# A change to a kernel

A Trainium2 kernel in raw Bass. Each change is traced through the code before it is run; then its result is given, and at the end why.

## The inputs

From the reference program:

~~~python
kernel_name = 'mk_cond_resid_d4_seqx_r8_8c8696'
~~~

The reference program's inputs, by name, type and shape:

~~~text
x: float32 [8, 256, 128]
cond_8: float32 [8, 8]
L0_cond_weight: float32 [8, 128, 128]
L0_cond_mask: float32 [128, 128]
L0_cond_bias: float32 [128]
L1_cond_W_base: float32 [128, 128]
L1_cond_b_base: float32 [128]
L1_cond_As: float32 [8, 16, 128]
L1_cond_Bs: float32 [8, 128, 16]
L2_cond_skill_gate: float32 [8, 128, 512]
L2_cond_skill_up: float32 [8, 128, 512]
L2_cond_skill_down: float32 [8, 512, 128]
L2_cond_shared_gate: float32 [128, 512]
L2_cond_shared_up: float32 [128, 512]
L2_cond_shared_down: float32 [512, 128]
L3_cond_W_up: float32 [8, 256, 128]
L3_cond_b_up: float32 [8, 256]
L3_cond_W_gate: float32 [8, 256, 128]
L3_cond_b_gate: float32 [8, 256]
L3_cond_W_down: float32 [8, 128, 256]
L3_cond_b_down: float32 [8, 128]
~~~

## The kernel

This version passes the check below.

~~~python
from contextlib import ExitStack
import numpy as np
import concourse.bass as bass
from concourse import mybir
F32 = mybir.dt.float32
F32R = mybir.dt.float32r
I32 = mybir.dt.int32
ALU = mybir.AluOpType
ACT = mybir.ActivationFunctionType
AX_X = mybir.AxisListType.X
P = 128
B, S, D = 8, 256, 128
E = 8
RANK = 16
LORA_SCALE = 32.0 / RANK
I_MOE = 512
H_L3 = 256
TOKENS = B * S
PAIR = 2 * S
PAIRS = B // 2
SLAB = 3 * 256
SLAB_GU = 512
HALVES = I_MOE // 256
SLABS_EXPERTS = E * HALVES
SLABS_L3 = E
SHARED_AT = (SLABS_EXPERTS + SLABS_L3) * SLAB
SLABS = SLABS_EXPERTS + SLABS_L3 + HALVES
MOE_LAYER_SCALE = 1.0 / 12
TBLK = D // RANK
UNITS_SHARED = PAIRS * 4
UNITS_ROUTED = B * 4
PREPS = UNITS_ROUTED + B
R0 = UNITS_SHARED
T0 = UNITS_SHARED + UNITS_ROUTED
W_SLOTS = 4
H_SLOTS = 4
DOWN_LAG = 3
ACC_AT = 2
ACC_BIAS = 2
WARM_UP = 6
GU_DVE = 256
GU_DVE_L3 = 128
DVE_ROUNDS = 3
POOL_SUMS = range(2, 4)
OUT_GROUPS = ((0, 1), (1, 2), (4, 5), (2, 3), (3, 4), (5, 6), (6, 7), (7, 8))
DMA = 16
C_BLOCK = 0
C_DELTA = C_BLOCK + E
C_RANK = C_DELTA + RANK
C_IDENT = C_RANK + E
C_COLS = C_IDENT + P
def build(nc, xT, cond, consts, w_l0, lin, vecs, slabs, outT):
    with ExitStack() as ctx:
        def sb(name, shape, dt=F32):
            return ctx.enter_context(nc.sbuf_tensor(name, shape, dt))
        def bank(name):
            return ctx.enter_context(nc.psum_tensor(name, [P, 512], F32))
        def sem(name):
            return ctx.enter_context(nc.semaphore(name))
        w_all = sb("w_all", [P, SLABS * SLAB])
        x_in = sb("x_in", [P, TOKENS])
        cond_sb = sb("cond_sb", [P, B, E])
        const_sb = sb("const_sb", [P, C_COLS])
        w_l0_sb = sb("w_l0_sb", [P, TBLK, P])
        lin_sb = sb("lin_sb", [P, 4, P])
        vec_sb = sb("vec_sb", [P, 2 + 5 * E])
        block_of = const_sb[:, C_BLOCK:C_BLOCK + E]
        delta = const_sb[:, C_DELTA:C_DELTA + RANK]
        rank_e = const_sb[:, C_RANK:C_RANK + E]
        ident = const_sb[:, C_IDENT:C_IDENT + P]
        mask, lora_a, lora_bT, w_baseT = (lin_sb[:, k, :] for k in range(4))
        bias_l0, bias_l1 = vec_sb[:, 0:1], vec_sb[:, 1:2]
        bias_l3 = vec_sb[:, 2:].rearrange("p (k e) -> p k e", e=E)
        cond_blk = sb("cond_blk", [P, B, E])
        cond_row = sb("cond_row", [P, B])
        cond_scaled = sb("cond_scaled", [P, B])
        y_diag = sb("y_diag", [P, B, RANK])
        lora_bw = sb("lora_bw", [P, B, P])
        base_i = sb("base_i", [P, P])
        w0_b = sb("w0_b", [P, B, P])
        r1_b = sb("r1_b", [P, B, P])
        m_b = sb("m_b", [P, B, P])
        c_b = sb("c_b", [P, B])
        x_res = sb("x_res", [P, TOKENS])
        x_hi = sb("x_hi", [P, TOKENS], F32R)
        x_lo = sb("x_lo", [P, TOKENS], F32R)
        top1 = sb("top1", [P, B])
        shifted = sb("shifted", [P, B, E])
        expd = sb("expd", [P, B, E])
        exp_sum = sb("exp_sum", [P, B])
        probs = sb("probs", [P, B, E])
        hit = sb("hit", [P, 2, B, E])
        key = sb("key", [P, B, E])
        first = sb("first", [P, 2, B])
        one_hot = sb("one_hot", [P, 2, B, E])
        rest = sb("rest", [P, B, E])
        top2 = sb("top2", [P, B])
        picked = sb("picked", [P, 2, B, E])
        w_pick = sb("w_pick", [P, 2, B])
        w_sum = sb("w_sum", [P, B])
        w_norm = sb("w_norm", [P, 2, B])
        w_part = sb("w_part", [P, 2, B])
        w_route = sb("w_route", [P, 2 * B])
        slab_at = sb("slab_at", [1, PREPS], I32)
        bias_prod = sb("bias_prod", [P, 5, B, E])
        bias_b = sb("bias_b", [P, 5, B])
        sh_hi = sb("sh_hi", [P, HALVES * SLAB], F32R)
        sh_lo = sb("sh_lo", [P, HALVES * SLAB], F32R)
        w_hi = sb("w_hi", [P, W_SLOTS, SLAB], F32R)
        w_lo = sb("w_lo", [P, W_SLOTS, SLAB], F32R)
        h_act = sb("h_act", [P, 2, 512])
        h_full = sb("h_full", [P, H_SLOTS, 512])
        h_hi = sb("h_hi", [P, H_SLOTS, 512], F32R)
        h_lo = sb("h_lo", [P, H_SLOTS, 512], F32R)
        zeros = sb("zeros", [P, S])
        silu_first = sb("silu_first", [P, 1])
        gate_ps = [bank("gate0"), bank("gate1")]
        up_ps = [bank("up0"), bank("up1")]
        acc_ps = ctx.enter_context(nc.psum_tensor("acc", [P, 2 * 512], F32))
        spare = [bank("spare0"), bank("spare1")]
        last_gate = [gate_ps[1][:, 0:S], gate_ps[0][:, 0:S]]
        last_up = [up_ps[1][:, 0:S], spare[1][:, 0:S]]
        m_banks = [gate_ps[0], up_ps[0], gate_ps[1], up_ps[1]]
        c_banks = [acc_ps[:, 0:512], acc_ps[:, 512:1024]]
        d_small, d_vecs, d_lin, d_w_l0, d_x, d_shared, d_experts, d_l3 = (
            sem(n) for n in ("d_small", "d_vecs", "d_lin", "d_w_l0", "d_x", "d_shared", "d_experts", "d_l3"))
        d_out = sem("d_out")
        dve_step, zeros_ready = sem("dve_step"), sem("zeros_ready")
        scaled_ready, bias_prod_ready = sem("scaled_ready"), sem("bias_prod_ready")
        y_ready, bw_ready = sem("y_ready"), sem("bw_ready")
        w0_sum, lora_sum = sem("w0_sum"), sem("lora_sum")
        w0_ready, r1_ready = sem("w0_ready"), sem("r1_ready")
        m_sum, m_ready = sem("m_sum"), sem("m_ready")
        c_sum = sem("c_sum")
        x2_sum, x2_ready, x2_hi, x2_lo = sem("x2_sum"), sem("x2_ready"), sem("x2_hi"), sem("x2_lo")
        shift_ready, exp_ready, table_ready = sem("shift_ready"), sem("exp_ready"), sem("table_ready")
        sh_hi_ready, sh_lo_ready = sem("sh_hi_ready"), sem("sh_lo_ready")
        gate_ready, up_ready = sem("gate_ready"), sem("up_ready")
        act_done, prod_done = sem("act_done"), sem("prod_done")
        h_hi_done, h_lo_done = sem("h_hi_done"), sem("h_lo_done")
        down_done = sem("down_done")
        acc_read = sem("acc_read")
        gu_hi_done, gu_lo_done, gu_lo2_done = sem("gu_hi_done"), sem("gu_lo_done"), sem("gu_lo2_done")
        wd_hi_done, wd_lo_done = sem("wd_hi_done"), sem("wd_lo_done")
        biased, summed = sem("biased"), sem("summed")
        x3_hi, x3_lo = sem("x3_hi"), sem("x3_lo")
        block = ctx.enter_context(nc.Block())
        def acc(group, n):
            return acc_ps[:, bass.ds((group % 2) * 512, n)]
        def l3_acc(t):
            return (acc(0, S), acc(1, S), spare[0][:, 0:S])[t % 3]
        def slab_of(engine, q):
            return engine.value_load(slab_at[0:1, bass.ds(q, 1)], min_val=0, max_val=SHARED_AT - SLAB)
        def rows(ap, b):
            return ap.unsqueeze(1).to_broadcast([P, b, ap.shape[-1]])
        @block.sync
        def _(sp):
            sp.dma_start(cond_sb[:, :, :], cond.unsqueeze(0).to_broadcast([P, B, E])).then_inc(d_small, DMA)
            sp.dma_start(const_sb[:, :], consts).then_inc(d_small, DMA)
            sp.dma_start(lin_sb[:, :, :], lin).then_inc(d_lin, DMA)
            sp.dma_start(x_in[:, :], xT).then_inc(d_x, DMA)
            sp.dma_start(w_all[:, SHARED_AT:], slabs[:, SHARED_AT:]).then_inc(d_shared, DMA)
            for e in range(E):
                at = slice(e * HALVES * SLAB, (e + 1) * HALVES * SLAB)
                sp.dma_start(w_all[:, at], slabs[:, at]).then_inc(d_experts, DMA)
            for e in range(0, E, 2):
                at = slice((SLABS_EXPERTS + e) * SLAB, (SLABS_EXPERTS + e + 2) * SLAB)
                sp.dma_start(w_all[:, at], slabs[:, at]).then_inc(d_l3, DMA)
            for first_b, after_b in OUT_GROUPS:
                last_b = after_b - 1
                if last_b in POOL_SUMS:
                    sp.wait_ge(summed, last_b - POOL_SUMS[0] + 1)
                else:
                    sp.wait_ge(acc_read, ACC_BIAS + PAIRS + B + last_b + 1)
                at = slice(first_b * S, after_b * S)
                sp.dma_start(outT[:, at], x_in[:, at]).then_inc(d_out, DMA)
            sp.wait_ge(d_out, len(OUT_GROUPS) * DMA)
        @block.tensor
        def _(pe):
            def mm(out, lhsT, rhs, start, stop):
                return nc.tensor.matmul(out, lhsT, rhs, start=start, stop=stop)
            def split_product(out, a_hi, a_lo, b_hi, b_lo, start=True, stop=True):
                mm(out, a_hi, b_hi, start, False)
                mm(out, a_hi, b_lo, False, False)
                return mm(out, a_lo, b_hi, False, stop)
            pe.wait_ge(zeros_ready, 1)
            for _ in range(WARM_UP):
                mm(acc_ps[:, 0:S], zeros[:, 0:P], zeros[:], True, True)
            pe.wait_ge(y_ready, 1)
            pe.wait_ge(d_w_l0, DMA)
            for k in range(2):
                for i in range(4):
                    last = mm(spare[k][:, i * P:(i + 1) * P], w_l0_sb[:, 4 * k + i, :],
                              y_diag[:].rearrange("p b t -> p (b t)"), True, True)
                last.then_inc(w0_sum, 1)
                pe.wait_ge(bw_ready, k + 1)
                mm(gate_ps[k][:], lora_a, lora_bw[:, 4 * k:4 * k + 4, :].rearrange("p b o -> p (b o)"),
                   True, True).then_inc(lora_sum, 1)
            pe.wait_ge(d_vecs, DMA)
            def bias_and_matrix(k):
                pe.wait_ge(r1_ready, k + 1)
                for b in range(4 * k, 4 * k + 4):
                    last = mm(c_banks[k][:, b % 4:b % 4 + 1], r1_b[:, b, :], bias_l0, True, True)
                last.then_inc(c_sum, 1)
                pe.wait_ge(w0_ready, 2)
                for b in range(4 * k, 4 * k + 4):
                    at = (b % 2) * P
                    last = mm(m_banks[b // 2][:, at:at + P], w0_b[:, b, :], r1_b[:, b, :], True, True)
                    if b % 2 == 1:
                        last.then_inc(m_sum, 1)
            bias_and_matrix(0)
            pe.wait_ge(d_x, DMA)
            def x2(p):
                pe.wait_ge(m_ready, p + 1)
                if p >= 2:
                    pe.wait_ge(x2_ready, p - 1)
                for k in range(2):
                    b = 2 * p + k
                    last = mm(spare[p % 2][:, k * S:(k + 1) * S], m_b[:, b, :],
                              x_in[:, b * S:(b + 1) * S], True, True)
                last.then_inc(x2_sum, 1)
            def banks_free(u, first_use):
                if not first_use:
                    pe.wait_ge(act_done, u - 1 if not isinstance(u, int) or u <= T0 + 1 else T0 + 2 * (u - 1 - T0))
                    pe.wait_ge(prod_done, u - 1)
            def shared_up(p, c, first_use=False):
                u = 4 * p + c
                banks_free(u, first_use)
                at = (c // 2) * SLAB + (c % 2) * P
                tok = bass.ds(p * PAIR, PAIR)
                for out, off, done in ((gate_ps[c % 2], 0, gate_ready), (up_ps[c % 2], 256, up_ready)):
                    w = slice(at + off, at + off + P)
                    split_product(out[:], sh_hi[:, w], sh_lo[:, w], x_hi[:, tok], x_lo[:, tok]).then_inc(done, 1)
            def hidden_split(u):
                pe.wait_ge(h_hi_done, u + 1)
                pe.wait_ge(h_lo_done, u + 1)
            def acc_bank_free(group):
                pe.wait_ge(acc_read, group + 1)
            def shared_down(p, c):
                u = 4 * p + c
                hidden_split(u)
                if c == 0:
                    acc_bank_free(p)
                at = (c // 2) * SLAB + SLAB_GU + (c % 2) * P
                w = slice(at, at + P)
                split_product(acc(p, 512), sh_hi[:, w], sh_lo[:, w], h_hi[:, c, :], h_lo[:, c, :],
                              c == 0, c == 3).then_inc(down_done, 1)
            def slab_up(u, q, slot, b):
                banks_free(u, False)
                pe.wait_ge(gu_hi_done, q + 1)
                pe.wait_ge(gu_lo_done, q + 1)
                pe.wait_ge(gu_lo2_done, q + 1)
                tok = bass.ds(b * S, S)
                for out, off, done in ((gate_ps[slot % 2], 0, gate_ready), (up_ps[slot % 2], 256, up_ready)):
                    for c in range(2):
                        w = slice(off + c * P, off + (c + 1) * P)
                        last = split_product(out[:, c * S:(c + 1) * S], w_hi[:, slot, w], w_lo[:, slot, w],
                                             x_hi[:, tok], x_lo[:, tok])
                    last.then_inc(done, 1)
            def slab_down(u, q, slot, out, start, stop):
                hidden_split(u)
                pe.wait_ge(wd_hi_done, q + 1)
                pe.wait_ge(wd_lo_done, q + 1)
                for c in range(2):
                    w = slice(SLAB_GU + c * P, SLAB_GU + (c + 1) * P)
                    h = slice(c * S, (c + 1) * S)
                    last = split_product(out, w_hi[:, slot, w], w_lo[:, slot, w],
                                         h_hi[:, slot, h], h_lo[:, slot, h],
                                         start and c == 0, stop and c == 1)
                last.then_inc(down_done, 1)
            def routed_down(b, j):
                if j == 0:
                    acc_bank_free(PAIRS + b)
                slab_down(R0 + 4 * b + j, 4 * b + j, j, acc(b, S), j == 0, j == 3)
            x2(0)
            bias_and_matrix(1)
            pe.wait_ge(x2_hi, 1)
            pe.wait_ge(x2_lo, 1)
            for c in range(4):
                pe.wait_ge(sh_hi_ready, c // 2 + 1)
                pe.wait_ge(sh_lo_ready, c // 2 + 1)
                if c < 2:
                    pe.wait_ge(m_ready, 2 * (c + 1))
                shared_up(0, c, first_use=c < 2)
                if c + 1 < PAIRS:
                    x2(c + 1)
                if c >= DOWN_LAG:
                    shared_down(0, c - DOWN_LAG)
            with pe.Fori(1, PAIRS) as p:
                pe.wait_ge(x2_hi, p + 1)
                pe.wait_ge(x2_lo, p + 1)
                for c in range(4):
                    shared_up(p, c)
                    shared_down(p if c >= DOWN_LAG else p - 1, (c - DOWN_LAG) % 4)
            for j in range(4):
                slab_up(R0 + j, j, j, 0)
                if j < DOWN_LAG:
                    shared_down(PAIRS - 1, 4 + j - DOWN_LAG)
                else:
                    routed_down(0, j - DOWN_LAG)
            with pe.Fori(1, B) as b:
                for j in range(4):
                    slab_up(R0 + 4 * b + j, 4 * b + j, j, b)
                    routed_down(b if j >= DOWN_LAG else b - 1, (j - DOWN_LAG) % 4)
            def l3_down(t):
                if t < 2:
                    acc_bank_free(PAIRS + B + t)
                elif t >= 3:
                    pe.wait_ge(acc_read, ACC_BIAS + PAIRS + B + t - 2)
                slab_down(T0 + t, UNITS_ROUTED + t, t % 4, l3_acc(t), True, True)
            def last_gate_up():
                t = B - 1
                q = UNITS_ROUTED + t
                banks_free(T0 + t, False)
                pe.wait_ge(gu_hi_done, q + 1)
                pe.wait_ge(gu_lo_done, q + 1)
                pe.wait_ge(gu_lo2_done, q + 1)
                tok = slice(t * S, (t + 1) * S)
                for c in range(2):
                    if c == 1:
                        pe.wait_ge(act_done, T0 + 2 * t)
                    for out, off, done in ((last_gate[c], 0, gate_ready), (last_up[c], 256, up_ready)):
                        w = slice(off + c * P, off + (c + 1) * P)
                        split_product(out, w_hi[:, t % 4, w], w_lo[:, t % 4, w],
                                      x_hi[:, tok], x_lo[:, tok]).then_inc(done, 1)
            def last_down():
                t = B - 1
                pe.wait_ge(acc_read, ACC_BIAS + PAIRS + B + t - 2)
                pe.wait_ge(wd_hi_done, PREPS)
                pe.wait_ge(wd_lo_done, PREPS)
                for c in range(2):
                    pe.wait_ge(h_hi_done, T0 + t + 1 + c)
                    pe.wait_ge(h_lo_done, T0 + t + 1 + c)
                    w = slice(SLAB_GU + c * P, SLAB_GU + (c + 1) * P)
                    h = slice(c * S, (c + 1) * S)
                    last = split_product(l3_acc(t), w_hi[:, t % 4, w], w_lo[:, t % 4, w],
                                         h_hi[:, t % 4, h], h_lo[:, t % 4, h], c == 0, c == 1)
                last.then_inc(down_done, 1)
            for t in range(B):
                pe.wait_ge(x3_hi, t + 1)
                pe.wait_ge(x3_lo, t + 1)
                if t == B - 1:
                    last_gate_up()
                else:
                    slab_up(T0 + t, UNITS_ROUTED + t, t % 4, t)
                if t < DOWN_LAG:
                    routed_down(B - 1, 4 + t - DOWN_LAG)
                else:
                    l3_down(t - DOWN_LAG)
            for t in range(B - DOWN_LAG, B - 1):
                l3_down(t)
            last_down()
        @block.scalar
        def _(act):
            act.dma_start(w_l0_sb[:, :, :], w_l0).then_inc(d_w_l0, DMA)
            act.dma_start(vec_sb[:, :], vecs).then_inc(d_vecs, DMA)
            act.wait_ge(shift_ready, 1)
            nc.scalar.activation(expd[:], shifted[:], ACT.Exp).then_inc(exp_ready, 1)
            act.wait_ge(d_shared, DMA)
            for k in range(HALVES):
                at = slice(k * SLAB, (k + 1) * SLAB)
                nc.scalar.activation(sh_hi[:, at], w_all[:, SHARED_AT + k * SLAB:SHARED_AT + (k + 1) * SLAB],
                                     ACT.Copy).then_inc(sh_hi_ready, 1)
            def x2(p):
                act.wait_ge(x2_sum, p + 1)
                act.wait_ge(acc_read, p // 2 + 1)
                for b in (2 * p, 2 * p + 1):
                    last = nc.scalar.activation(x_res[:, b * S:(b + 1) * S],
                                                spare[p % 2][:, (b % 2) * S:(b % 2 + 1) * S],
                                                ACT.Identity, bias=c_b[:, b:b + 1])
                last.then_inc(x2_ready, 1)
                act.wait_ge(x2_ready, p + 1)
                at = slice(p * PAIR, (p + 1) * PAIR)
                nc.scalar.activation(x_hi[:, at], x_res[:, at], ACT.Copy).then_inc(x2_hi, 1)
            x2(0)
            def gelu(u, k):
                act.wait_ge(gate_ready, u + 1)
                if not (isinstance(u, int) and u < 2):
                    act.wait_ge(prod_done, u - 1)
                nc.scalar.activation(h_act[:, k, :], gate_ps[k][:], ACT.Gelu_apprx_tanh).then_inc(act_done, 1)
            def round_h(u, slot):
                act.wait_ge(prod_done, u + 1)
                if not (isinstance(u, int) and u < H_SLOTS):
                    act.wait_ge(down_done, u + 1 - H_SLOTS)
                nc.scalar.activation(h_hi[:, slot, :], h_full[:, slot, :], ACT.Copy).then_inc(h_hi_done, 1)
            def round_gate_up(q):
                slot = q % 4 if isinstance(q, int) else q[1]
                q = q if isinstance(q, int) else q[0]
                at = act.value_load(slab_at[0:1, bass.ds(q, 1)], min_val=0, max_val=SHARED_AT - SLAB)
                if not (isinstance(q, int) and q < 4):
                    act.wait_ge(up_ready, q + R0 - 3)
                nc.scalar.activation(w_hi[:, slot, 0:SLAB_GU], w_all[:, bass.ds(at, SLAB_GU)],
                                     ACT.Copy).then_inc(gu_hi_done, 1)
            def round_down(q):
                slot = q % 4 if isinstance(q, int) else q[1]
                q = q if isinstance(q, int) else q[0]
                at = act.value_load(slab_at[0:1, bass.ds(q, 1)], min_val=0, max_val=SHARED_AT - SLAB)
                if not (isinstance(q, int) and q < 4):
                    act.wait_ge(down_done, q + R0 - 3)
                nc.scalar.activation(w_hi[:, slot, SLAB_GU:], w_all[:, bass.ds(at + SLAB_GU, SLAB - SLAB_GU)],
                                     ACT.Copy).then_inc(wd_hi_done, 1)
            gelu(0, 0)
            for c in range(1, 4):
                x2(c)
                gelu(c, c % 2)
                round_h(c - 1, c - 1)
            with act.Fori(1, PAIRS - 1) as p:
                for c in range(4):
                    gelu(4 * p + c, c % 2)
                    round_h(4 * p + c - 1, (c - 1) % 4)
            act.wait_ge(table_ready, 1)
            act.wait_ge(d_experts, E * DMA)
            for c in range(4):
                u = 4 * (PAIRS - 1) + c
                gelu(u, u % 2)
                round_h(u - 1, (u - 1) % 4)
                if c >= 1:
                    round_gate_up(c - 1)
                if c == 3:
                    round_down(0)
            def routed_batch(b, static):
                for j in range(4):
                    u = R0 + 4 * b + j
                    gelu(u, j % 2)
                    round_h(u - 1, (j - 1) % 4)
                    round_gate_up(4 * b + j + 3 if static else (4 * b + j + 3, (j + 3) % 4))
                    round_down(4 * b + j + 1 if static else (4 * b + j + 1, (j + 1) % 4))
            routed_batch(0, True)
            act.wait_ge(d_l3, E // 2 * DMA)
            with act.Fori(1, B) as b:
                routed_batch(b, False)
            def add_bias(t):
                act.wait_ge(down_done, T0 + t + 1)
                act.wait_ge(acc_read, ACC_BIAS + PAIRS + B + t)
                nc.scalar.activation(x_in[:, t * S:(t + 1) * S], l3_acc(t), ACT.Identity,
                                     bias=bias_b[:, 4, t:t + 1]).then_inc(acc_read, 1)
            nc.scalar.activation(silu_first[:], cond_sb[:, 0, 0:1], ACT.Silu)
            for t in range(B - 1):
                u = T0 + t
                act.wait_ge(gate_ready, u + 1)
                act.wait_ge(prod_done, u - 1)
                for c in range(2):
                    nc.scalar.activation(h_act[:, t % 2, c * S:(c + 1) * S],
                                         gate_ps[t % 2][:, c * S:(c + 1) * S], ACT.Silu,
                                         bias=bias_b[:, c, t:t + 1]).then_inc(act_done, 1)
                round_h(u - 1, (u - 1) % 4)
                if UNITS_ROUTED + t + 3 < PREPS:
                    round_gate_up(UNITS_ROUTED + t + 3)
                if t == DVE_ROUNDS:
                    act.wait_ge(wd_hi_done, UNITS_ROUTED + 1 + DVE_ROUNDS)
                if DVE_ROUNDS <= t < B - 2:
                    round_down(UNITS_ROUTED + t + 1)
            t = B - 1
            u = T0 + t
            act.wait_ge(prod_done, u - 1)
            for c in range(2):
                act.wait_ge(gate_ready, u + 1 + c)
                nc.scalar.activation(h_act[:, t % 2, c * S:(c + 1) * S], last_gate[c], ACT.Silu,
                                     bias=bias_b[:, c, t:t + 1]).then_inc(act_done, 1)
                if c == 0:
                    add_bias(2)
                    round_h(u - 1, (u - 1) % 4)
                    round_down(PREPS - 1)
            add_bias(3)
            act.wait_ge(down_done, u + 1 - H_SLOTS)
            for c in range(2):
                act.wait_ge(prod_done, u + 1 + c)
                h = slice(c * S, (c + 1) * S)
                nc.scalar.activation(h_hi[:, t % 4, h], h_full[:, t % 4, h], ACT.Copy).then_inc(h_hi_done, 1)
        @block.gpsimd
        def _(pool):
            pool.wait_ge(scaled_ready, 1)
            pool.wait_ge(d_lin, DMA)
            for k in range(2):
                bb = slice(4 * k, 4 * k + 4)
                nc.gpsimd.tensor_tensor(lora_bw[:, bb], rows(lora_bT, 4),
                                        cond_scaled[:, bb].unsqueeze(2).to_broadcast([P, 4, P]),
                                        ALU.mult).then_inc(bw_ready, 1)
            pool.wait_ge(d_shared, DMA)
            for k in range(HALVES):
                at = slice(k * SLAB, (k + 1) * SLAB)
                pool.wait_ge(sh_hi_ready, k + 1)
                nc.gpsimd.tensor_tensor(sh_lo[:, at], w_all[:, SHARED_AT + k * SLAB:SHARED_AT + (k + 1) * SLAB],
                                        sh_hi[:, at].bitcast(F32), ALU.subtract).then_inc(sh_lo_ready, 1)
            for p in range(1, PAIRS):
                pool.wait_ge(x2_hi, p + 1)
                at = slice(p * PAIR, (p + 1) * PAIR)
                nc.gpsimd.tensor_tensor(x_lo[:, at], x_res[:, at], x_hi[:, at].bitcast(F32),
                                        ALU.subtract).then_inc(x2_lo, 1)
            pool.wait_ge(table_ready, 1)
            pool.wait_ge(d_vecs, DMA)
            for k in range(5):
                nc.gpsimd.tensor_tensor(bias_prod[:, k], rows(bias_l3[:, k], B), one_hot[:, 0],
                                        ALU.mult).then_inc(bias_prod_ready, 1)
            def lo_down(q, slot):
                at = pool.value_load(slab_at[0:1, bass.ds(q, 1)], min_val=0, max_val=SHARED_AT - SLAB)
                pool.wait_ge(wd_hi_done, q + 1)
                nc.gpsimd.tensor_tensor(w_lo[:, slot, SLAB_GU:], w_all[:, bass.ds(at + SLAB_GU, SLAB - SLAB_GU)],
                                        w_hi[:, slot, SLAB_GU:].bitcast(F32), ALU.subtract).then_inc(wd_lo_done, 1)
            def lo_gate_up(q, slot, split=GU_DVE):
                at = pool.value_load(slab_at[0:1, bass.ds(q, 1)], min_val=0, max_val=SHARED_AT - SLAB)
                pool.wait_ge(gu_hi_done, q + 1)
                n = SLAB_GU - split
                nc.gpsimd.tensor_tensor(w_lo[:, slot, split:SLAB_GU], w_all[:, bass.ds(at + split, n)],
                                        w_hi[:, slot, split:SLAB_GU].bitcast(F32),
                                        ALU.subtract).then_inc(gu_lo2_done, 1)
            def lo_x3(b):
                pool.wait_ge(x3_hi, b + 1)
                at = bass.ds(b * S, S)
                nc.gpsimd.tensor_tensor(x_lo[:, at], x_res[:, at], x_hi[:, at].bitcast(F32),
                                        ALU.subtract).then_inc(x3_lo, 1)
            pool.wait_ge(table_ready, 1)
            pool.wait_ge(d_experts, E * DMA)
            for q in range(3):
                lo_gate_up(q, q)
            lo_down(0, 0)
            for q in range(4):
                lo_gate_up(q + 3, (q + 3) % 4)
                lo_down(q + 1, (q + 1) % 4)
            pool.wait_ge(d_l3, E // 2 * DMA)
            with pool.Fori(1, B) as b:
                for j in range(4):
                    lo_gate_up(4 * b + j + 3, (j + 3) % 4)
                    lo_down(4 * b + j + 1, (j + 1) % 4)
                    if j == 3:
                        lo_x3(b - 1)
            for q in range(UNITS_ROUTED + 1, PREPS):
                if q + 2 < PREPS:
                    lo_gate_up(q + 2, (q + 2) % 4, GU_DVE_L3)
                lo_down(q, q % 4)
                if q == UNITS_ROUTED + 4:
                    lo_x3(B - 1)
            for t in POOL_SUMS:
                pool.wait_ge(acc_read, ACC_BIAS + PAIRS + B + t + 1)
                at = slice(t * S, (t + 1) * S)
                nc.gpsimd.tensor_tensor(x_in[:, at], x_in[:, at], x_res[:, at], ALU.add).then_inc(summed, 1)
        @block.vector
        def _(dve):
            V = nc.vector
            steps = [0]
            def then(ins):
                steps[0] += 1
                ins.then_inc(dve_step, 1)
                dve.wait_ge(dve_step, steps[0])
            def over_e(ap):
                return ap.unsqueeze(2).to_broadcast([P, B, E])
            def choose():
                then(V.tensor_tensor(hit[:, 0], cond_sb[:], over_e(top1[:]), ALU.is_equal))
                then(V.tensor_tensor(key[:], hit[:, 0], rows(rank_e, B), ALU.mult))
                then(V.tensor_reduce(first[:, 0], key[:], AX_X, ALU.max))
                then(V.tensor_tensor(one_hot[:, 0], rows(rank_e, B), over_e(first[:, 0]), ALU.is_equal))
            def choose_second():
                then(V.scalar_tensor_tensor(rest[:], one_hot[:, 0], -3.0e38, cond_sb[:], ALU.mult, ALU.add))
                then(V.tensor_reduce(top2[:], rest[:], AX_X, ALU.max))
                then(V.tensor_tensor(hit[:, 1], rest[:], over_e(top2[:]), ALU.is_equal))
                then(V.tensor_tensor(key[:], hit[:, 1], rows(rank_e, B), ALU.mult))
                then(V.tensor_reduce(first[:, 1], key[:], AX_X, ALU.max))
                then(V.tensor_tensor(one_hot[:, 1], rows(rank_e, B), over_e(first[:, 1]), ALU.is_equal))
            def weigh():
                dve.wait_ge(exp_ready, 1)
                then(V.tensor_reduce(exp_sum[:], expd[:], AX_X, ALU.add))
                then(V.reciprocal(exp_sum[:], exp_sum[:]))
                then(V.tensor_tensor(probs[:], expd[:], over_e(exp_sum[:]), ALU.mult))
                then(V.tensor_tensor(picked[:].rearrange("p k b e -> p k (b e)"),
                                     one_hot[:].rearrange("p k b e -> p k (b e)"),
                                     rows(probs[:].rearrange("p b e -> p (b e)"), 2), ALU.mult))
                then(V.tensor_reduce(w_pick[:], picked[:], AX_X, ALU.add))
            def normalise():
                then(V.tensor_tensor(w_sum[:], w_pick[:, 0], w_pick[:, 1], ALU.add))
                then(V.reciprocal(w_sum[:], w_sum[:]))
                then(V.tensor_tensor(w_norm[:], w_pick[:], rows(w_sum[:], 2), ALU.mult))
                then(V.tensor_scalar(w_part[:], w_norm[:], 1.0 - MOE_LAYER_SCALE, None, ALU.mult))
                then(V.scalar_tensor_tensor(w_route[:].rearrange("p (b k) -> p k b", k=2), w_norm[:],
                                            MOE_LAYER_SCALE, w_part[:], ALU.mult, ALU.add))
            def tabulate():
                table = slab_at[0:1, 0:UNITS_ROUTED].rearrange("p (b k h) -> p k b h", k=2, h=HALVES)
                for k in range(2):
                    for h in range(HALVES):
                        V.tensor_scalar(table[:, k, :, h], first[0:1, k], -float(HALVES * SLAB),
                                        float((E * HALVES + h) * SLAB), ALU.mult, ALU.add)
                V.tensor_scalar(slab_at[0:1, UNITS_ROUTED:], first[0:1, 0], -float(SLAB),
                                float((SLABS_EXPERTS + E) * SLAB), ALU.mult, ALU.add).then_inc(table_ready, 1)
            def choose_biases():
                then(V.tensor_reduce(bias_b[:], bias_prod[:], AX_X, ALU.add))
            V.memset(zeros[:], 0.0).then_inc(zeros_ready, 1)
            dve.wait_ge(d_small, 2 * DMA)
            then(V.tensor_tensor(cond_blk[:], cond_sb[:], rows(block_of, B), ALU.mult))
            then(V.tensor_reduce(cond_row[:], cond_blk[:], AX_X, ALU.add))
            V.tensor_tensor(y_diag[:], cond_row[:].unsqueeze(2).to_broadcast([P, B, RANK]),
                            rows(delta, B), ALU.mult).then_inc(y_ready, 1)
            V.tensor_scalar(cond_scaled[:], cond_row[:], LORA_SCALE, None, ALU.mult).then_inc(scaled_ready, 1)
            then(V.tensor_reduce(top1[:], cond_sb[:], AX_X, ALU.max))
            V.tensor_tensor(shifted[:], cond_sb[:], over_e(top1[:]), ALU.subtract).then_inc(shift_ready, 1)
            choose()
            dve.wait_ge(d_lin, DMA)
            then(V.tensor_tensor(base_i[:], ident, w_baseT, ALU.add))
            for k in range(2):
                dve.wait_ge(w0_sum, k + 1)
                kk = slice(4 * k, 4 * k + 4)
                V.tensor_tensor(
                    w0_b[:].rearrange("o b (k t) -> o k b t", t=RANK)[:, kk],
                    spare[k][:].rearrange("o (k b t) -> o k b t", k=4, t=RANK),
                    mask.rearrange("o (k t) -> o k t", t=RANK)[:, kk].unsqueeze(2).to_broadcast([P, 4, B, RANK]),
                    ALU.mult).then_inc(w0_ready, 1)
                dve.wait_ge(lora_sum, k + 1)
                V.tensor_tensor(r1_b[:, 4 * k:4 * k + 4, :], gate_ps[k][:].rearrange("c (b o) -> c b o", b=4),
                                rows(base_i[:], 4), ALU.add).then_inc(r1_ready, 1)
            dve.wait_ge(r1_ready, 2)
            dve.wait_ge(d_vecs, DMA)
            for k in range(PAIRS):
                if k % 2 == 0:
                    dve.wait_ge(c_sum, k // 2 + 1)
                    V.tensor_scalar(c_b[:, 2 * k:2 * k + 4], c_banks[k // 2][:, 0:4], bias_l1, None,
                                    ALU.add).then_inc(acc_read, 1)
                dve.wait_ge(m_sum, k + 1)
                bb = slice(2 * k, 2 * k + 2)
                V.tensor_tensor(m_b[:, bb, :],
                                m_banks[k][:, 0:2 * P].rearrange("c (b o) -> c b o", b=2),
                                r1_b[:, bb, :], ALU.add).then_inc(m_ready, 1)
                if k == 1:
                    choose_second()
                if k == 2:
                    dve.wait_ge(x2_hi, 1)
                    V.tensor_tensor(x_lo[:, 0:PAIR], x_res[:, 0:PAIR], x_hi[:, 0:PAIR].bitcast(F32),
                                    ALU.subtract).then_inc(x2_lo, 1)
            tabulate()
            def lo_h(u, slot):
                dve.wait_ge(h_hi_done, u + 1)
                V.tensor_tensor(h_lo[:, slot, :], h_full[:, slot, :], h_hi[:, slot, :].bitcast(F32),
                                ALU.subtract).then_inc(h_lo_done, 1)
            def full_slot_free(u):
                if not (isinstance(u, int) and u < H_SLOTS):
                    dve.wait_ge(h_lo_done, u + 1 - H_SLOTS)
            def product(u, slot, weight=None):
                k = slot % 2
                full_slot_free(u)
                dve.wait_ge(act_done, u + 1)
                dve.wait_ge(up_ready, u + 1)
                if weight is None:
                    ins = V.tensor_tensor(h_full[:, slot, :], h_act[:, k, :], up_ps[k][:], ALU.mult)
                else:
                    ins = V.scalar_tensor_tensor(h_full[:, slot, :], h_act[:, k, :], weight, up_ps[k][:],
                                                 ALU.mult, ALU.mult)
                ins.then_inc(prod_done, 1)
            def add_acc(group, n, down):
                at = group * n
                dve.wait_ge(down_done, down)
                V.tensor_tensor(x_res[:, bass.ds(at, n)], acc(group, n), x_res[:, bass.ds(at, n)],
                                ALU.add).then_inc(acc_read, 1)
            def round_x3(b):
                dve.wait_ge(acc_read, ACC_BIAS + PAIRS + b + 1)
                at = bass.ds(b * S, S)
                V.tensor_copy(x_hi[:, at], x_res[:, at]).then_inc(x3_hi, 1)
            def lo_gate_up(q, slot, at=None, split=GU_DVE):
                if at is None:
                    at = slab_of(dve, q)
                dve.wait_ge(gu_hi_done, q + 1)
                V.tensor_tensor(w_lo[:, slot, 0:split], w_all[:, bass.ds(at, split)],
                                w_hi[:, slot, 0:split].bitcast(F32), ALU.subtract).then_inc(gu_lo_done, 1)
            product(0, 0)
            for c in range(1, 4):
                product(c, c)
                lo_h(c - 1, c - 1)
                if c == 1:
                    weigh()
                if c == 2:
                    normalise()
                if c == 3:
                    dve.wait_ge(bias_prod_ready, 5)
                    choose_biases()
            def shared_pair(p, last):
                for c in range(4):
                    u = 4 * p + c
                    product(u, c)
                    lo_h(u - 1, (c - 1) % 4)
                    if c == ACC_AT:
                        add_acc(p - 1, PAIR, 4 * p)
                    if last and c >= 1:
                        lo_gate_up(c - 1, c - 1)
            with dve.Fori(1, PAIRS - 1) as p:
                shared_pair(p, False)
            dve.wait_ge(table_ready, 1)
            dve.wait_ge(d_experts, E * DMA)
            shared_pair(PAIRS - 1, True)
            def routed_batch(b, start):
                for j in range(4):
                    u = R0 + 4 * b + j
                    product(u, j, w_route[:, bass.ds(2 * b + j // 2, 1)])
                    lo_h(u - 1, (j - 1) % 4)
                    if j == ACC_AT:
                        if start:
                            add_acc(PAIRS - 1, PAIR, R0)
                        else:
                            add_acc(b - 1, S, R0 + 4 * b)
                    if j == 3 and not start:
                        round_x3(b - 1)
                    lo_gate_up(4 * b + j + 3, (j + 3) % 4)
            routed_batch(0, True)
            dve.wait_ge(d_l3, E // 2 * DMA)
            with dve.Fori(1, B) as b:
                routed_batch(b, False)
            def round_down(q, at):
                dve.wait_ge(wd_hi_done, q)
                dve.wait_ge(down_done, q + R0 - 3)
                V.tensor_copy(w_hi[:, q % 4, SLAB_GU:],
                              w_all[:, bass.ds(at + SLAB_GU, SLAB - SLAB_GU)]).then_inc(wd_hi_done, 1)
            l3_at = {}
            def l3_slab(q):
                if q not in l3_at:
                    l3_at[q] = slab_of(dve, q)
                return l3_at[q]
            def finish(t):
                dve.wait_ge(down_done, T0 + t + 1)
                at = slice(t * S, (t + 1) * S)
                V.scalar_tensor_tensor(x_in[:, at], l3_acc(t), bias_b[:, 4, t:t + 1], x_res[:, at],
                                       ALU.add, ALU.add).then_inc(acc_read, 1)
            for t in range(B - 1):
                u = T0 + t
                dve.wait_ge(up_ready, u + 1)
                full_slot_free(u)
                for c in range(2):
                    dve.wait_ge(act_done, T0 + 2 * t + c + 1)
                    at = slice(c * S, (c + 1) * S)
                    last = V.scalar_tensor_tensor(h_full[:, t % 4, at], up_ps[t % 2][:, at],
                                                  bias_b[:, 2 + c, t:t + 1], h_act[:, t % 2, at],
                                                  ALU.add, ALU.mult)
                last.then_inc(prod_done, 1)
                if t < DVE_ROUNDS:
                    l3_slab(UNITS_ROUTED + t + 1)
                if UNITS_ROUTED + t + 3 < PREPS:
                    l3_slab(UNITS_ROUTED + t + 3)
                lo_h(u - 1, (u - 1) % 4)
                if t < DVE_ROUNDS:
                    round_down(UNITS_ROUTED + t + 1, l3_slab(UNITS_ROUTED + t + 1))
                if t == ACC_AT:
                    add_acc(B - 1, S, T0)
                if t == ACC_AT + 1:
                    round_x3(B - 1)
                if 4 <= t < 4 + POOL_SUMS[0]:
                    finish(t - 4)
                if UNITS_ROUTED + t + 3 < PREPS:
                    q = UNITS_ROUTED + t + 3
                    lo_gate_up(q, q % W_SLOTS, l3_slab(q), GU_DVE_L3)
            t = B - 1
            u = T0 + t
            full_slot_free(u)
            for c in range(2):
                dve.wait_ge(act_done, T0 + 2 * t + c + 1)
                dve.wait_ge(up_ready, u + 1 + c)
                at = slice(c * S, (c + 1) * S)
                V.scalar_tensor_tensor(h_full[:, t % 4, at], last_up[c], bias_b[:, 2 + c, t:t + 1],
                                       h_act[:, t % 2, at], ALU.add, ALU.mult).then_inc(prod_done, 1)
                if c == 0:
                    lo_h(u - 1, (u - 1) % 4)
            dve.wait_ge(acc_read, ACC_BIAS + PAIRS + B + 4)
            finish(4)
            for c in range(2):
                dve.wait_ge(h_hi_done, u + 1 + c)
                h = slice(c * S, (c + 1) * S)
                V.tensor_tensor(h_lo[:, t % 4, h], h_full[:, t % 4, h], h_hi[:, t % 4, h].bitcast(F32),
                                ALU.subtract).then_inc(h_lo_done, 1)
            for t in range(5, B):
                finish(t)
def constants():
    p = np.arange(P)
    c = np.zeros((P, C_COLS), np.float32)
    c[:, C_BLOCK:C_BLOCK + E] = p[:, None] // RANK == np.arange(E)
    c[:, C_DELTA:C_DELTA + RANK] = p[:, None] % RANK == np.arange(RANK)
    c[:, C_RANK:C_RANK + E] = E - np.arange(E)
    c[:, C_IDENT:] = np.eye(P)
    return c
def kernel(x, cond_8, L0_cond_weight, L0_cond_mask, L0_cond_bias, L1_cond_W_base, L1_cond_b_base,
           L1_cond_As, L1_cond_Bs, L2_cond_skill_gate, L2_cond_skill_up, L2_cond_skill_down,
           L2_cond_shared_gate, L2_cond_shared_up, L2_cond_shared_down, L3_cond_W_up, L3_cond_b_up,
           L3_cond_W_gate, L3_cond_b_gate, L3_cond_W_down, L3_cond_b_down):
    import concourse.bacc as bacc
    from concourse.bass_utils import run_bass_kernel_spmd
    a = np.asarray
    cat = np.concatenate
    def moe_slabs(gate, up, down):
        n = gate.shape[0]
        cols = [w.reshape(n, D, HALVES, 256).transpose(1, 0, 2, 3) for w in (gate, up)]
        rows = down.reshape(n, HALVES, 2, P, D).transpose(3, 0, 1, 2, 4).reshape(P, n, HALVES, 2 * D)
        return cat([*cols, rows], axis=3).reshape(P, n * HALVES * SLAB)
    up3, gate3 = (a(w).transpose(2, 0, 1) for w in (L3_cond_W_up, L3_cond_W_gate))
    down3 = a(L3_cond_W_down).transpose(2, 0, 1).reshape(2, P, E, D).transpose(1, 2, 0, 3).reshape(P, E, 2 * D)
    slabs = cat([
        moe_slabs(a(L2_cond_skill_gate), a(L2_cond_skill_up), a(L2_cond_skill_down)),
        cat([up3, gate3, down3], axis=2).reshape(P, E * SLAB),
        moe_slabs(a(L2_cond_shared_gate)[None], a(L2_cond_shared_up)[None], a(L2_cond_shared_down)[None]),
    ], axis=1)
    w_l0 = a(L0_cond_weight).reshape(E, D, TBLK, RANK).transpose(0, 3, 2, 1).reshape(P, TBLK, D)
    lin = np.stack([a(L0_cond_mask), a(L1_cond_As).reshape(P, D),
                    a(L1_cond_Bs).transpose(0, 2, 1).reshape(P, D), a(L1_cond_W_base).T], axis=1)
    chunks = [a(v).reshape(E, 2, P).transpose(2, 1, 0).reshape(P, 2 * E) for v in (L3_cond_b_up, L3_cond_b_gate)]
    vecs = cat([a(L0_cond_bias)[:, None], a(L1_cond_b_base)[:, None], *chunks, a(L3_cond_b_down).T], axis=1)
    data = {
        "xT": a(x).transpose(2, 0, 1).reshape(P, TOKENS), "cond": a(cond_8), "consts": constants(),
        "w_l0": w_l0, "lin": lin, "vecs": vecs, "slabs": slabs,
    }
    data = {k: np.ascontiguousarray(v) for k, v in data.items()}
    nc = bacc.Bacc("TRN2", target_bir_lowering=False, num_devices=1)
    args = {k: nc.dram_tensor(k, v.shape, F32, kind="ExternalInput").ap() for k, v in data.items()}
    outT = nc.dram_tensor("outT", (P, TOKENS), F32, kind="ExternalOutput").ap()
    build(nc, outT=outT, **args)
    r = run_bass_kernel_spmd(nc, [data], core_ids=[0])
    got = r.results[0]["outT"]
    return np.ascontiguousarray(got.reshape(P, B, S).transpose(1, 2, 0))
~~~

## The check

Each version is built for the chip and then run in the instruction-level simulator with its race detector on. The run must end, and the outputs must be finite and agree with the reference within bounds. A version can fail by a data race, a semaphore race, a deadlock, NaN or inf, wrong values, a read of memory that it has not written, or a refusal by the build. The simulator fills memory that was never written with NaN and refuses most reads of bytes that still belong to an earlier tile.

## Change 1, to the kernel above

~~~diff
--- before.py
+++ after.py
@@ -113,7 +113,7 @@
         h_hi = sb("h_hi", [P, H_SLOTS, 512], F32R)
         h_lo = sb("h_lo", [P, H_SLOTS, 512], F32R)
         zeros = sb("zeros", [P, S])
-        silu_first = sb("silu_first", [P, 1])
+        table_first = sb("table_first", [P, 2])
         gate_ps = [bank("gate0"), bank("gate1")]
         up_ps = [bank("up0"), bank("up1")]
         acc_ps = ctx.enter_context(nc.psum_tensor("acc", [P, 2 * 512], F32))
@@ -122,17 +122,17 @@
         last_up = [up_ps[1][:, 0:S], spare[1][:, 0:S]]
         m_banks = [gate_ps[0], up_ps[0], gate_ps[1], up_ps[1]]
         c_banks = [acc_ps[:, 0:512], acc_ps[:, 512:1024]]
-        d_small, d_vecs, d_lin, d_w_l0, d_x, d_shared, d_experts, d_l3 = (
-            sem(n) for n in ("d_small", "d_vecs", "d_lin", "d_w_l0", "d_x", "d_shared", "d_experts", "d_l3"))
+        d_small, d_vecs, d_lin, d_w_l0, d_w_l0b, d_x, d_shared, d_experts, d_l3 = (
+            sem(n) for n in ("d_small", "d_vecs", "d_lin", "d_w_l0", "d_w_l0b", "d_x", "d_shared", "d_experts", "d_l3"))
         d_out = sem("d_out")
         dve_step, zeros_ready = sem("dve_step"), sem("zeros_ready")
         scaled_ready, bias_prod_ready = sem("scaled_ready"), sem("bias_prod_ready")
-        y_ready, bw_ready = sem("y_ready"), sem("bw_ready")
+        y_ready, bw_ready, bw_ready2 = sem("y_ready"), sem("bw_ready"), sem("bw_ready2")
         w0_sum, lora_sum = sem("w0_sum"), sem("lora_sum")
         w0_ready, r1_ready = sem("w0_ready"), sem("r1_ready")
         m_sum, m_ready = sem("m_sum"), sem("m_ready")
         c_sum = sem("c_sum")
-        x2_sum, x2_ready, x2_hi, x2_lo = sem("x2_sum"), sem("x2_ready"), sem("x2_hi"), sem("x2_lo")
+        x2_sum, x2_ready, x2_hi, x2_lo_first, x2_lo = sem("x2_sum"), sem("x2_ready"), sem("x2_hi"), sem("x2_lo_first"), sem("x2_lo")
         shift_ready, exp_ready, table_ready = sem("shift_ready"), sem("exp_ready"), sem("table_ready")
         sh_hi_ready, sh_lo_ready = sem("sh_hi_ready"), sem("sh_lo_ready")
         gate_ready, up_ready = sem("gate_ready"), sem("up_ready")
@@ -157,7 +157,10 @@
         def _(sp):
             sp.dma_start(cond_sb[:, :, :], cond.unsqueeze(0).to_broadcast([P, B, E])).then_inc(d_small, DMA)
             sp.dma_start(const_sb[:, :], consts).then_inc(d_small, DMA)
+            sp.dma_start(w_l0_sb[:, 0:4, :], w_l0[:, 0:4, :]).then_inc(d_w_l0, DMA)
             sp.dma_start(lin_sb[:, :, :], lin).then_inc(d_lin, DMA)
+            sp.dma_start(w_l0_sb[:, 4:8, :], w_l0[:, 4:8, :]).then_inc(d_w_l0b, DMA)
+            sp.dma_start(vec_sb[:, :], vecs).then_inc(d_vecs, DMA)
             sp.dma_start(x_in[:, :], xT).then_inc(d_x, DMA)
             sp.dma_start(w_all[:, SHARED_AT:], slabs[:, SHARED_AT:]).then_inc(d_shared, DMA)
             for e in range(E):
@@ -187,13 +190,13 @@
             for _ in range(WARM_UP):
                 mm(acc_ps[:, 0:S], zeros[:, 0:P], zeros[:], True, True)
             pe.wait_ge(y_ready, 1)
-            pe.wait_ge(d_w_l0, DMA)
             for k in range(2):
+                pe.wait_ge((d_w_l0, d_w_l0b)[k], DMA)
                 for i in range(4):
                     last = mm(spare[k][:, i * P:(i + 1) * P], w_l0_sb[:, 4 * k + i, :],
                               y_diag[:].rearrange("p b t -> p (b t)"), True, True)
                 last.then_inc(w0_sum, 1)
-                pe.wait_ge(bw_ready, k + 1)
+                pe.wait_ge((bw_ready, bw_ready2)[k], 1)
                 mm(gate_ps[k][:], lora_a, lora_bw[:, 4 * k:4 * k + 4, :].rearrange("p b o -> p (b o)"),
                    True, True).then_inc(lora_sum, 1)
             pe.wait_ge(d_vecs, DMA)
@@ -274,21 +277,22 @@
                 slab_down(R0 + 4 * b + j, 4 * b + j, j, acc(b, S), j == 0, j == 3)
             x2(0)
             bias_and_matrix(1)
+            x2(1)
             pe.wait_ge(x2_hi, 1)
-            pe.wait_ge(x2_lo, 1)
+            pe.wait_ge(x2_lo_first, 1)
             for c in range(4):
                 pe.wait_ge(sh_hi_ready, c // 2 + 1)
                 pe.wait_ge(sh_lo_ready, c // 2 + 1)
                 if c < 2:
                     pe.wait_ge(m_ready, 2 * (c + 1))
                 shared_up(0, c, first_use=c < 2)
-                if c + 1 < PAIRS:
-                    x2(c + 1)
+                if c + 2 < PAIRS:
+                    x2(c + 2)
                 if c >= DOWN_LAG:
                     shared_down(0, c - DOWN_LAG)
             with pe.Fori(1, PAIRS) as p:
                 pe.wait_ge(x2_hi, p + 1)
-                pe.wait_ge(x2_lo, p + 1)
+                pe.wait_ge(x2_lo, p)
                 for c in range(4):
                     shared_up(p, c)
                     shared_down(p if c >= DOWN_LAG else p - 1, (c - DOWN_LAG) % 4)
@@ -352,10 +356,9 @@
             last_down()
         @block.scalar
         def _(act):
-            act.dma_start(w_l0_sb[:, :, :], w_l0).then_inc(d_w_l0, DMA)
-            act.dma_start(vec_sb[:, :], vecs).then_inc(d_vecs, DMA)
             act.wait_ge(shift_ready, 1)
             nc.scalar.activation(expd[:], shifted[:], ACT.Exp).then_inc(exp_ready, 1)
+            nc.scalar.activation(table_first[:, 0:1], cond_sb[:, 0, 0:1], ACT.Gelu_apprx_tanh)
             act.wait_ge(d_shared, DMA)
             for k in range(HALVES):
                 at = slice(k * SLAB, (k + 1) * SLAB)
@@ -373,6 +376,7 @@
                 at = slice(p * PAIR, (p + 1) * PAIR)
                 nc.scalar.activation(x_hi[:, at], x_res[:, at], ACT.Copy).then_inc(x2_hi, 1)
             x2(0)
+            x2(1)
             def gelu(u, k):
                 act.wait_ge(gate_ready, u + 1)
                 if not (isinstance(u, int) and u < 2):
@@ -401,7 +405,8 @@
                                      ACT.Copy).then_inc(wd_hi_done, 1)
             gelu(0, 0)
             for c in range(1, 4):
-                x2(c)
+                if c + 1 < PAIRS:
+                    x2(c + 1)
                 gelu(c, c % 2)
                 round_h(c - 1, c - 1)
             with act.Fori(1, PAIRS - 1) as p:
@@ -434,7 +439,7 @@
                 act.wait_ge(acc_read, ACC_BIAS + PAIRS + B + t)
                 nc.scalar.activation(x_in[:, t * S:(t + 1) * S], l3_acc(t), ACT.Identity,
                                      bias=bias_b[:, 4, t:t + 1]).then_inc(acc_read, 1)
-            nc.scalar.activation(silu_first[:], cond_sb[:, 0, 0:1], ACT.Silu)
+            nc.scalar.activation(table_first[:, 1:2], cond_sb[:, 0, 0:1], ACT.Silu)
             for t in range(B - 1):
                 u = T0 + t
                 act.wait_ge(gate_ready, u + 1)
@@ -471,11 +476,9 @@
         def _(pool):
             pool.wait_ge(scaled_ready, 1)
             pool.wait_ge(d_lin, DMA)
-            for k in range(2):
-                bb = slice(4 * k, 4 * k + 4)
-                nc.gpsimd.tensor_tensor(lora_bw[:, bb], rows(lora_bT, 4),
-                                        cond_scaled[:, bb].unsqueeze(2).to_broadcast([P, 4, P]),
-                                        ALU.mult).then_inc(bw_ready, 1)
+            nc.gpsimd.tensor_tensor(lora_bw[:, 4:8], rows(lora_bT, 4),
+                                    cond_scaled[:, 4:8].unsqueeze(2).to_broadcast([P, 4, P]),
+                                    ALU.mult).then_inc(bw_ready2, 1)
             pool.wait_ge(d_shared, DMA)
             for k in range(HALVES):
                 at = slice(k * SLAB, (k + 1) * SLAB)
@@ -593,6 +596,10 @@
             V.tensor_tensor(shifted[:], cond_sb[:], over_e(top1[:]), ALU.subtract).then_inc(shift_ready, 1)
             choose()
             dve.wait_ge(d_lin, DMA)
+            dve.wait_ge(scaled_ready, 1)
+            V.tensor_tensor(lora_bw[:, 0:4], rows(lora_bT, 4),
+                            cond_scaled[:, 0:4].unsqueeze(2).to_broadcast([P, 4, P]),
+                            ALU.mult).then_inc(bw_ready, 1)
             then(V.tensor_tensor(base_i[:], ident, w_baseT, ALU.add))
             for k in range(2):
                 dve.wait_ge(w0_sum, k + 1)
@@ -622,7 +629,7 @@
                 if k == 2:
                     dve.wait_ge(x2_hi, 1)
                     V.tensor_tensor(x_lo[:, 0:PAIR], x_res[:, 0:PAIR], x_hi[:, 0:PAIR].bitcast(F32),
-                                    ALU.subtract).then_inc(x2_lo, 1)
+                                    ALU.subtract).then_inc(x2_lo_first, 1)
             tabulate()
             def lo_h(u, slot):
                 dve.wait_ge(h_hi_done, u + 1)
~~~

### Trace

1. Hunks in order.
 - `silu_first` [P,1] becomes `table_first` [P,2].
 - New semaphores `d_w_l0b`, `bw_ready2`, `x2_lo_first`.
 - SP now issues `w_l0` as two halves (`d_w_l0`, `d_w_l0b`) and `vecs` (`d_vecs`).
 - PE waits per half for `w_l0_sb`, and waits `bw_ready`/`bw_ready2` at 1.
 - PE issues `x2(1)` after `bias_and_matrix(1)`, then `x2(c + 2)` in the first shared loop; it waits `x2_lo_first` once, then `x2_lo` at p.
 - ACT loses its two DMAs and gains a one-column gelu. `x2(1)` moves before `gelu(0)`, and `x2(c + 1)` runs in the loop. The silu dummy takes column 1.
 - Pool writes only `lora_bw[:, 4:8]`; DVE writes `lora_bw[:, 0:4]`. DVE's pair-0 `x_lo` increments `x2_lo_first`.

2. Space. Bytes per partition: w_all 79872; the four token buffers 32768 (112640); w_l0_sb, lora_bw, w0_b, r1_b, m_b 20480 (133120); lin 2048 (135168); sh pair 12288 (147456); w pair 24576 (172032); the h buffers 28672 (200704); zeros 1024 (201728); consts, base_i, y_diag 1664 (203392); and the small tensors about 5650, giving near 209040. The Trainium skill's SBUF page gives about 208 KiB usable, 212992 bytes. Growth is 4 bytes, so roughly 3.9 KB remain, and rounding a few small tensors does not use that up.

3. Weight halves. Does PE read any column before its DMA lands? k=0 reads `w_l0_sb[:, 0..3]` after `d_w_l0` >= 16; k=1 reads 4..7 after `d_w_l0b` >= 16. Each semaphore has exactly one DMA, so 16 means the complete transfer, as the DMA page requires. `d_vecs` also still has one DMA, and PE, DVE and Pool each wait for 16. ACT reads no `vec_sb` column itself; its biases are `c_b` and `bias_b`. The removed ACT DMAs left no wait without a producer.

4. `lora_bw` first half. DVE executes `dve.wait_ge(d_lin, DMA)` and then `dve.wait_ge(scaled_ready, 1)`. The first covers `lora_bT` in `lin_sb`. The second covers its own `cond_scaled` write, which the vector page says needs a semaphore because DRAIN is no visibility fence. Shapes are [P,4,128] for output and both broadcast operands, all fp32 in SBUF from partition 0, legal for this engine.
 PE at k=0 waits `bw_ready` >= 1, from DVE only; at k=1 `bw_ready2` >= 1, from Pool only. With one shared semaphore either writer could have met the k=0 wait; the separate name excludes that. Pool's concurrent write covers other bytes.

5. Does that DVE insertion create a cycle? DVE's first wait on PE is `w0_sum` >= 1, after the new instruction. PE increments `w0_sum` before waiting for `bw_ready`. DVE's new instruction depends on a DMA and itself. No cycle here. `base_i` still waits on `dve_step`, which counts only `then` calls, so the new instruction does not shift it.

6. Early `x2(1)` on PE. It waits `m_ready` >= 2. DVE gives those at k=0 and k=1 from `m_sum` 1 and 2, both produced by `bias_and_matrix(0)`. It writes `spare[1]`, last read by DVE for `w0_b` with k=1; `bias_and_matrix(0)` already waited `w0_ready` >= 2, and that read is what increments the second count. No bank conflict. `m_b[:, 2:4]` is covered by `m_ready` 2, and `x_in` by `d_x`.

7. Remaining PE `x2` calls. c=0: `x2(2)` writes `spare[0]` after `x2_ready` >= 1, ACT having drained pair 0; `m_ready` >= 3. c=1: `x2(3)` writes `spare[1]` after `x2_ready` >= 2; `m_ready` >= 4. c=2, 3: none. `x2_sum` ends at 4, as ACT's four calls need.

8. ACT order: x2(0), x2(1), gelu(0), x2(2), gelu(1), round_h(0), x2(3), gelu(2), round_h(1), gelu(3), round_h(2). Does x2(1) before gelu(0) block PE? PE issues x2(1) ahead of its `x2_hi` wait, so `x2_sum` reaches 2 independently of gelu. `acc_read` >= 1 comes from DVE k=0, and `c_b[:, 2:4]` is in that write. x2(2) needs `x2_sum` 3, which PE issues after `shared_up(0, 0)`; that needs `x2_lo_first`. DVE gives it at k=2, needing `c_sum` 2 and `m_sum` 3 from `bias_and_matrix(1)`, before x2(1) in PE order. And `x2_ready` 2 for PE's x2(3) is before gelu(0). The chain moves forward. x2(2) and x2(3) wait `acc_read` >= 2, set before `c_b[:, 4:8]` is read.

9. The `x2_lo` split. ACT can now reach `x2_hi` = 2 before DVE has made pair 0's `x_lo`, so Pool's p=1 subtraction may complete first. Could that satisfy PE's pair-0 wait? It cannot: that wait is `x2_lo_first` >= 1, incremented by DVE alone. Pool increments `x2_lo` for pairs 1, 2, 3. PE waits 1 at p=1, 2 at p=2, 3 at p=3. No wait still expects a fourth increment. The loop value as a wait count has the same kind as `p + 1` beside it.

10. Later writes to `x_res`. `add_acc(0, ...)` in DVE waits `down_done` 4; pair 0's `x_lo` reader was DVE itself, and PE waited for its completion before producing those downs. `add_acc(1, ...)` waits `down_done` 8, which follows PE's `x2_lo` >= 1, hence Pool's read. For pair 3, PE waited 3. ACT's pair 1 write is disjoint from the pair 0 slice DVE reads for `x_lo`.

11. The dummy gelu reads `cond_sb[:, 0, 0:1]`. ACT passed `shift_ready`, which DVE raises after `dve.wait_ge(d_small, 2 * DMA)`, so the bytes are written and ordered. Column 0 and, later, column 1 of `table_first` are disjoint and never read. The gelu comes after `exp_ready` is incremented by Exp; nothing counts it.

12. Weighing. No fault was found on the traced paths. The riskiest new access is Pool's pair-1 `x_lo` completing ahead of DVE's pair-0 `x_lo`, closed by `pe.wait_ge(x2_lo_first, 1)` with `pe.wait_ge(x2_lo, p)`. Second is the early write of `spare[1]`, closed by `pe.wait_ge(w0_ready, 2)`. The version is expected to pass, with a small residue for builder details not printed.

Verdict before the run: it passes the check (chance of passing: 92 in 100).

### Result

The version passed the check.

## Why change 1 passed

A near version failed with a semaphore race:

~~~text
SemaphoreRace: PE (I-100) waits for semaphore $103 d_w_l0 >= 16, which can be met by SP (I-54) (incremented it to 16) and also by SP (I-56) (incremented it to 32): on hardware the wait may pass after either.
~~~

From that version to this one (the hunks that bear on the fault; 4 others are left out):

~~~diff
--- before.py
+++ after.py
@@ -123,6 +123,6 @@
         m_banks = [gate_ps[0], up_ps[0], gate_ps[1], up_ps[1]]
         c_banks = [acc_ps[:, 0:512], acc_ps[:, 512:1024]]
-        d_small, d_vecs, d_lin, d_w_l0, d_x, d_shared, d_experts, d_l3 = (
-            sem(n) for n in ("d_small", "d_vecs", "d_lin", "d_w_l0", "d_x", "d_shared", "d_experts", "d_l3"))
+        d_small, d_vecs, d_lin, d_w_l0, d_w_l0b, d_x, d_shared, d_experts, d_l3 = (
+            sem(n) for n in ("d_small", "d_vecs", "d_lin", "d_w_l0", "d_w_l0b", "d_x", "d_shared", "d_experts", "d_l3"))
         d_out = sem("d_out")
         dve_step, zeros_ready = sem("dve_step"), sem("zeros_ready")
@@ -160,5 +160,5 @@
             sp.dma_start(w_l0_sb[:, 0:4, :], w_l0[:, 0:4, :]).then_inc(d_w_l0, DMA)
             sp.dma_start(lin_sb[:, :, :], lin).then_inc(d_lin, DMA)
-            sp.dma_start(w_l0_sb[:, 4:8, :], w_l0[:, 4:8, :]).then_inc(d_w_l0, DMA)
+            sp.dma_start(w_l0_sb[:, 4:8, :], w_l0[:, 4:8, :]).then_inc(d_w_l0b, DMA)
             sp.dma_start(vec_sb[:, :], vecs).then_inc(d_vecs, DMA)
             sp.dma_start(x_in[:, :], xT).then_inc(d_x, DMA)
@@ -192,5 +192,5 @@
             pe.wait_ge(y_ready, 1)
             for k in range(2):
-                pe.wait_ge(d_w_l0, (k + 1) * DMA)
+                pe.wait_ge((d_w_l0, d_w_l0b)[k], DMA)
                 for i in range(4):
                     last = mm(spare[k][:, i * P:(i + 1) * P], w_l0_sb[:, 4 * k + i, :],
~~~

The easiest place to break was the split load of `w_l0_sb`. The unchanged kernel was safe because one DMA raised `d_w_l0` and PE waited for 16 once. Change 1 makes two DMAs from SP, with `lin` between them, and PE needs the first half before the second.

The near version raised `d_w_l0` from both and had PE use `pe.wait_ge(d_w_l0, (k + 1) * DMA)`. Its message says the k=0 wait for 16 can be met by SP (I-54) and also by SP (I-56). This version sends the second half to `d_w_l0b` and waits `pe.wait_ge((d_w_l0, d_w_l0b)[k], DMA)`, so each wait has one producer and 16 means that half has landed.

The rule is in the message. The Trainium skill's DMA page agrees: DMAs may finish out of issue order, and two in flight on one semaphore can fill each other's count. With the shared semaphore, PE could multiply by columns that had not landed; that harm on a chip is not run.

The same separation holds in change 1 for `bw_ready` (DVE) against `bw_ready2` (Pool), and for `x2_lo_first` (DVE) against `x2_lo` (Pool).

The trace in hindsight. Step 3 decided it for the load: one DMA per semaphore, so each wait for 16 has one producer. Steps 4 and 9 close the same question for `lora_bw` and `x_lo`; step 9's counts recount correctly, Pool raising `x2_lo` three times and PE waiting 1, 2, 3. Step 12 ranks the `x_lo` order as the riskiest access, while the near run names the `d_w_l0` wait, which step 3 had already closed. The space sum of step 2 recounts to about 209040 bytes of about 208 KiB. The pass settles the builder doubt left in step 12 for the build and simulator only; the chip is not run.

To carry over. When one DMA is split into two so that a consumer can start on the first half, check that each half raises its own semaphore, or that the second half's increment is ordered after the first's or after the wait for the first, since otherwise a smaller count on a shared one does not say which half landed.
